# A change to a kernel

A Trainium2 kernel in raw Bass. Each change is traced through the code before it is run; then its result is given, and at the end why.

## The inputs

From the reference program:

~~~python
kernel_name = 'mk_seq_postln_d1_jaxref_r4_0c1eed'
~~~

The reference program's inputs, by name, type and shape:

~~~text
L0_attn_x: float32 [2, 2048, 256]
L0_attn_Wd: float32 [256, 256]
L0_attn_bd: float32 [256]
L0_attn_Wi: float32 [256, 256]
L0_attn_bi: float32 [256]
L0_attn_gamma: float32 [256]
L0_attn_beta: float32 [256]
L0_ffn_Wg: float32 [8, 256]
L0_ffn_routing_bias: float32 [8]
L0_ffn_W1: float32 [8, 682, 256]
L0_ffn_W2: float32 [8, 682, 256]
L0_ffn_W3: float32 [8, 256, 682]
L0_ffn_Ws1: float32 [682, 256]
L0_ffn_Ws2: float32 [682, 256]
L0_ffn_Ws3: float32 [256, 682]
~~~

## The kernel

This version passes the check below. Parts that the changes do not touch are left out, as marked.

~~~python
from contextlib import ExitStack
import numpy as np
import concourse.bass as bass
from concourse import mybir
P = 128
ALU = mybir.AluOpType
ACT = mybir.ActivationFunctionType
F32 = mybir.dt.float32
F16 = mybir.dt.float16
U32 = mybir.dt.uint32
AX_X = mybir.AxisListType.X
I32 = mybir.dt.int32
LN_EPS = 1e-5
TT = 512
JT = TT // P
TB = 256
JB = TB // P
TL = 384
JL = TL // P
XS = 16.0
# ... lines 21 to 25 left out
class Tally:
    def __init__(self, eng, sem, per_turn=0, turn=0):
        self.eng, self.sem, self.base, self.n = eng, sem, turn * per_turn, 0
    def add(self, ins):
        self.n += 1
        return ins.then_inc(self.sem, 1)
    def wait(self):
        self.eng.wait_ge(self.sem, self.base + self.n)
def build(nc, xT, x_tok, small, wpack, out):
    E1 = wpack.shape[0]
    E = E1 - 1
    K = 4
    N, D = x_tok.shape
    B = 2
    H = 682
    FC, REM, KD = dims(H, D)
    NC = FC + 1
    NT = N // P
    NSTEP = N // TT
    AHEAD = 2
    EARLY = NSTEP - AHEAD
# ... lines 47 to 52 left out
    MW = KD * (2 * FC + 1) * P
# ... lines 54 to 61 left out
    Q = 32
    QV = REM - Q
    MIXED = [(0, Q + 2 * QV), (R2, R2 + Q)]
    BIG = 32768.0
    GW = E + K
    CHOSEN = 3.0e38
    PAST = -3.0e38
# ... lines 69 to 75 stand in the diff
    TAIL_BANK = 3
    assert small.shape[1] == SM and KD == 2 and B == 2 and JB == 2 and NG * P < BIG
    assert HVS == 4 and NC == 6
# ... lines 79 to 83 left out
    RW = D + E
    xs = nc.dram_tensor("rows_by_place", [NG * P, RW], F32, kind="Internal").ap()
    xs_values = xs[:, 0:D].bitcast(F16)
    ctx = ExitStack()
    with ctx:
        def sb(name, shape, dt):
            return ctx.enter_context(nc.sbuf_tensor(name, shape, dt))
        def sem(name):
            return ctx.enter_context(nc.semaphore(name))
        sm = sb("sm", [P, SM], F32)
        ident = sb("ident", [P, P], F32)
        tri = sb("tri", [P, P], F16)
        ones = sb("ones", [P, P], F16)
        zeros = sb("zeros", [P, RW], F32)
# ... lines 98 to 100 left out
        y_values = y_rows[:, :, 0:D].bitcast(F16)
        y_hl = y_values.rearrange("p n (s d) -> p n s d", s=2)
        y_weights = y_rows[:, :, D:RW]
        work = sb("work", [P, 13, KD * TT], F32)
        def kt(n):
            return work[:, n, :].rearrange("p (k t) -> p k t", k=KD)
        def jd(n):
# ... lines 108 to 114 stand in the diff
        low_row = sb("low_row", [P, 1], F32)
        low_sign = sb("low_sign", [P, 1], F32)
        start_state = sb("start_state", [P, 1], F32)
        half_beta = sb("half_beta", [P, D], F32)
        stat1 = [sb(f"stat1{b}", [P, JT, 3], F32) for b in range(B)]
        stat2 = [sb(f"stat2{b}", [P, JT, 3], F32) for b in range(B)]
        ve = sb("ve", [P, JT], F32)
        rs1 = [sb(f"rs1{b}", [P, JT], F32) for b in range(B)]
# ... lines 123 to 128 stand in the diff
        top = sb("top", [P, NT, 8], F32)
        best = sb("best", [P, NT, 8], F32)
        ex = sb("ex", [P, NT, E], F32)
        es = sb("es", [P, NT], F32)
        iota_r = sb("iota_r", [P, JB], F32)
        mask_h = sb("mask_h", [P, NT, E], F16)
# ... lines 135 to 148 left out
        wshared = sb("wshared", [P, 2 * (MW + DW)], F16)
# ... lines 150 to 152 left out
        wa, w3 = zip(*[weight_set(f) for f in
                       [work[:, w * SETW:(w + 1) * SETW, :].rearrange("p n f -> p (n f)").bitcast(F16)
                        for w in range(2)] + [wshared]])
        SH = 2
        xb = ([sb(f"xb{n}", [P, 2 * KD, TB], F16) for n in range(2)]
              + [sb(f"xb_odd{n}", [P, 2 * KD, TB], F16) for n in range(2)]
              + [sb(f"xb_tail{n}", [P, 2 * KD, TL], F16) for n in range(2)])
        sil = sb("sil", [P, SLOTS, TL], F32)
        g32 = sb("g32", [P, SLOTS, TL], F32)
# ... lines 162 to 167 stand in the diff
        nstat = [sb(f"nstat{n}", [P, 2 * JT, 3], F32) for n in range(2)]
        nv, nr, na, nb = ([sb(f"{name}{n}", [P, 8], F32) for n in range(2)] for name in ("nv", "nr", "na", "nb"))
        psA = ctx.enter_context(nc.psum_tensor("psA", [P, 4, 512], F32))
        psB = ctx.enter_context(nc.psum_tensor("psB", [P, 2, 512], F32))
        psC = ctx.enter_context(nc.psum_tensor("psC", [P, 2, 512], F32))
        small_loaded = sem("small_loaded")
        first_half_loaded = sem("first_half_loaded")
# ... lines 175 to 181 stand in the diff
        bases_written = sem("bases_written")
        consts_ready = sem("consts_ready")
        pool_steps = sem("pool_steps")
        convert_steps = sem("convert_steps")
        products_ready = sem("products_ready")
# ... lines 187 to 194 left out
        states_ready = sem("states_ready")
# ... lines 196 to 199 left out
        rstd1_ready = sem("rstd1_ready")
        rstd2_ready = sem("rstd2_ready")
        first_normed = sem("first_normed")
# ... lines 203 to 211 stand in the diff
        early_steps = sem("early_steps")
        route_steps = sem("route_steps")
        mask_ready = sem("mask_ready")
# ... lines 215 to 219 left out
        scattered = [[sem(f"scattered{k}_{i}") for i in range(FLIGHT if k == 0 else 2)] for k in range(K)]
# ... lines 221 to 258 left out
        def gated_rows(g, c, r, end, T):
            if isinstance(g, int) and g < 2 or c % SLOTS == 0:
                return g32[r:end, c % SLOTS, 0:T]
            return psC[r:end, c % SLOTS - 1, 0:T]
        block = ctx.enter_context(nc.Block())
        gamma = sm[:, OG:OG + D]
        beta = sm[:, OB:OB + D]
        rb = sm[:, OR:OR + E]
# ... lines 267 to 277 stand in the diff
        UP_PIECES = 4
        def parts_of(w, a, m):
# ... lines 280 to 282 left out
        LOW_ORDER = [*range(0, NSTEP, B), *range(1, NSTEP, B)]
        def low_rank(s):
            return LOW_ORDER.index(s) + 1
        def step_of(n):
            return B * (n % (NT // B) // JT) + n // (NT // B)
        def tok(s):
            return (s % B) * (N // B) + s // B * TT
# ... lines 290 to 312 left out
        def early_slot(i):
            return 4 + (SA - i) % 2
# ... lines 315 to 329 left out
        def blocks_until(eng, e):
            full, odd, first, _ = expert_row(eng, e)
            return eng.snap(eng.snap(first + full) + odd)
        FINISH = [[S1 + q for q in OWN[i]] + list(range(sum(EXTRA[:i]), sum(EXTRA[:i + 1]))) for i in range(S2)]
        LOTS = [i for i in range(S2) if FINISH[i]]
# ... lines 335 to 347 left out
        def _(sp):
            def load_wdi(m):
                sp.dma_start(sm[:, OW + m * HALF:OW + (m + 1) * HALF], small[:, OW + m * HALF:OW + (m + 1) * HALF])\
# ... lines 351 to 353 left out
            def fill_spare():
                sp.wait_ge(consts_ready, NCONST)
                sp.dma_start(xs[spare:NG * P, :].rearrange("(n p) d -> p n d", p=P),
                             zeros[:, :].unsqueeze(1).to_broadcast([P, NG - spare // P, RW])).then_inc(spare_filled, 16)
            def room_for(b):
                if not isinstance(b, int):
                    counted(sp, xb_loaded, LOADS * b)
                    counted(sp, up_ready, NC * (b - 1))
                    return
                if b > 0:
                    sp.wait_ge(xb_loaded, LOADS * b)
                if b > 1:
                    sp.wait_ge(up_ready, NC * (b - 1))
            def load_shared(b, n, J, slot):
                room_for(b)
                for j in range(J):
                    sp.dma_start_transpose(out=xb[slot][:, :, j * P:(j + 1) * P],
                                           in_=one_row(y_values, n + j)).then_inc(xb_loaded, 16)
                if J < JL:
                    sp.sem_inc(xb_loaded, LOADS - 16 * J)
            def load_ahead(i):
# ... lines 375 to 383 stand in the diff
            def fill_residual(s):
                sp.wait_ge(first_normed, s - B + 1)
                if s == B:
                    sp.wait_ge(half_beta_ready, 1)
                sp.dma_start(u[s % B], half_beta[:, :].unsqueeze(1).to_broadcast([P, JT, D]))\
                    .then_inc(u_filled[s % B], 16)
            sp.dma_start(xt[0][:, 1:KD, :], xT[:, 1:KD, 0:TT]).then_inc(xT_loaded[0], 16)
            load_wdi(1)
            sp.dma_start(sm[:, 0:OW], small[:, 0:OW]).then_inc(small_loaded, 16)
# ... lines 393 to 396 left out
            for s in steps:
                if B <= s + 1 < NSTEP:
                    fill_residual(s + 1)
                if s + AHEAD + 1 < NSTEP:
                    load_turned(s + AHEAD + 1)
                if s == 1:
                    fill_spare()
                if s == EARLY:
# ... lines 405 to 407 left out
            sp.wait_ge(blocks_ready, 1)
            def load_rows(T, b, group, slot):
                room_for(SA + b)
                J = T // P
                for j in range(J):
                    r0 = nc.s_assert_within(sp.snap((group + j) * P), 0, (NG - 1) * P)
                    sp.dma_start_transpose(out=xb[slot][:, :, j * P:(j + 1) * P], in_=xs_values[bass.ds(r0, P), :])\
                        .then_inc(xb_loaded, 16)
                if J < JL:
                    sp.sem_inc(xb_loaded, LOADS - 16 * J)
                counted(sp, down_read, SA + b)
                counted(sp, row_weights_loaded, 16 * b + 16)
                r0 = nc.s_assert_within(sp.snap(group * P), 0, (NG - J) * P)
                sp.dma_start(row_weights[slot][:, :, :],
                             xs[bass.ds(r0, T), D:RW].rearrange("(j p) e -> p j e", p=P)).then_inc(row_weights_loaded, 16)
            for e in range(E):
                row = expert_row(sp, e)
                if e < K:
                    for i, landed in enumerate(scattered[e]):
                        sp.wait_ge(landed, 16 * len(range(i, NT, len(scattered[e]))))
                sp.wait_ge(pads_written[e], 16 * JB)
                expert_blocks(sp, e % 2, row, load_rows)
            r = blocks_until(sp, E - 1)
# ... lines 431 to 433 left out
        def _(pool):
            pool.memset(zeros[:, :], 0.0).then_inc(consts_ready, 1)
            pool.memset(ones[:, :], 1.0).then_inc(consts_ready, 1)
            pool.memset(ident[:, :], 0.0).then_inc(bases_written, 1)
# ... lines 438 to 440 left out
            pool.affine_select(out=ident[:, :], in_=ident[:, :], compare_op=ALU.not_equal, fill=1.0, base=0,
                               pattern=[[-1, P]], channel_multiplier=1).then_inc(consts_ready, 1)
            pool.affine_select(out=tri[:, :], in_=tri[:, :], compare_op=ALU.is_gt, fill=0.0, base=0,
                               pattern=[[1, P]], channel_multiplier=-1).then_inc(consts_ready, 1)
            pool.memset(seg[:, :, 0:1], 0.0).then_inc(consts_ready, 1)
# ... lines 446 to 451 stand in the diff
            pool.memset(best[:, :, K:8], PAST).then_inc(consts_ready, 1)
            pool.iota(iota_r[:, :], pattern=[[P, JB]], base=0, channel_multiplier=1,
                      allow_small_or_imprecise_dtypes=True).then_inc(consts_ready, 1)
# ... lines 455 to 460 left out
            pool.wait_ge(consts_ready, NCONST)
            t = Tally(pool, pool_steps)
# ... lines 463 to 468 stand in the diff
            def rstd2(s):
                b = s % B
                pool.wait_ge(moments2_ready, s + 1)
                if s >= B:
                    pool.wait_ge(y_ready, s - B + 1)
                pool.wait_ge(rstd1_ready, s + 1)
                t.add(pool.tensor_scalar(ve[:, :], stat2[b][:, :, 2], 1.0 / D, LN_EPS / 4.0, ALU.mult, ALU.add))
                t.add(pool.tensor_scalar(nm2[:, :], stat2[b][:, :, 1], -1.0, 1.0, ALU.mult, ALU.mult))
                t.wait()
# ... lines 478 to 483 stand in the diff
                pool.dma_start(u[b], x_tok[tok(s):tok(s) + TT, :].rearrange("(j p) d -> p j d", p=P),
                               accum_op=ALU.add).then_inc(x_loaded[b], 16)
            def add_beta(s):
                pool.wait_ge(first_x_loaded[s], 16)
                pool.tensor_tensor(u[s], u[s], half_beta[:, :].unsqueeze(1).to_broadcast([P, JT, D]), ALU.add)\
# ... lines 489 to 507 left out
            pool.wait_ge(states_ready, 1)
            add_beta(0)
            pool.wait_ge(states_ready, 2)
            add_beta(1)
            pool.wait_ge(xT_loaded[0], 32)
            fetch(0)
            for s in steps:
                rstd1(s)
# ... lines 516 to 521 stand in the diff
            def convert_step(t, n, w, i):
                a, m = pieces[i // 2]
                if i == 0:
# ... lines 525 to 533 left out
            def conversion(n):
                return Tally(pool, convert_steps, 3 * len(pieces) + 3, n - 2)
# ... lines 536 to 539 left out
            pool.wait_ge(products_ready, 4 * NSTEP)
            pool.wait_ge(states_turned, 2 * NSTEP)
            pool.wait_ge(first_normed, NSTEP)
# ... lines 543 to 547 left out
            def pad_rows(e):
                for j in range(JB):
                    pool.indirect_dma_start(
                        out=xs, out_offset=bass.IndirectOffsetOnAxis(ap=pad_at[:, e, j:j + 1], axis=0),
                        in_=zeros[:, :], in_offset=None, bounds_check=NG * P - 1, oob_is_err=False)\
                        .then_inc(pads_written[e], 16)
            def scatter_first(beside):
                for n in range(NT):
                    if n % JT == 0:
                        pool.wait_ge(y_low_ready, low_rank(B * (n % (NT // B) // JT) + n // (NT // B)))
# ... lines 558 to 636 left out
            t = Tally(pool, pool_lot_steps)
            for n, lot in enumerate((POOL_LOT, len(LOTS) - 1)):
                m = JB * len(FINISH[LOTS[lot]])
                nstat_, nv_, nr_, na_, nb_ = (row[lot % 2] for row in (nstat, nv, nr, na, nb))
                assert m <= 2 * JT
# ... lines 642 to 649 left out
        def _(act):
            act.dma_start(xt[0][:, 0:1, :], xT[:, 0:1, 0:TT]).then_inc(first_half_loaded, 16)
            act.wait_ge(wdi_loaded[0], 16)
            act.activation(nstat[0][:, 0, 0:1], sm[:, OW:OW + 1], ACT.Sigmoid).then_inc(sigmoid_loaded, 1)
            act.wait_ge(sigmoid_loaded, 1)
            act.wait_ge(small_loaded, 16)
            def acts(s, ms=range(KD)):
                b = s % B
                if s >= B:
                    act.wait_ge(states_ready, 2 * (s - B) + 2)
                for m in ms:
                    act.wait_ge(products_ready, 4 * s + 2 * m + 1)
                    act.activation(dec[b][:, m, :], psA[:, 2 * m, :], ACT.Sigmoid, bias=bd[:, m:m + 1])\
                        .then_inc(products_read, 1)
                    act.wait_ge(products_ready, 4 * s + 2 * m + 2)
                    act.activation(inj[b][:, m, :], psA[:, 2 * m + 1, :], ACT.Identity, bias=bi[:, m:m + 1])\
                        .then_inc(products_read, 1)
            def normed(s):
                b = s % B
                g0 = tok(s) // P
                act.wait_ge(rstd2_ready, s + 1)
                for j in range(JT):
                    last = act.activation(y[:, g0 + j, :], zr[b][:, j, :], ACT.Identity,
                                          scale=rs2[b][:, j:j + 1], bias=nb2[b][:, j:j + 1])
                last.then_inc(y_ready, 1)
# ... lines 675 to 705 stand in the diff
                    act.wait_ge(gated_ready, NC * g + c + 1 - SLOTS + HVS)
                    n = P if c < FC else R2
                    r0 = 0 if c < FC else R2
                    act.activation(sil[r0:r0 + n, c % SLOTS, 0:T], psA[0:n, chunk_bank(c, T), 0:T], ACT.Silu,
                                   scale=1.0 / (XS * WS)).then_inc(silu_ready, 1)
                def high(c):
                    act.wait_ge(gated_ready, NC * g + c + 1 + HVS)
                    n = P if c < FC else R2
                    act.activation(g_hi[0:n, c, 0:T], gated_rows(g, c, 0, n, T), ACT.Copy).then_inc(gated_high_ready, 1)
                    if c == FC:
                        act.wait_ge(gated_high_ready, NC * g + c + 1)
                        act.activation(g_hi[R2 + Q:P, c, 0:T], g_hi[0:Q, c, 0:T], ACT.Copy).then_inc(high_doubled, 1)
# ... lines 718 to 733 left out
            def expert_rows(e, T, b, group, slot):
# ... lines 735 to 739 left out
                for j in range(J):
                    last = act.activation(eb[:, j, :], down_sum(j), ACT.Copy,
                                          scale=row_weights[slot][:, j, e:e + 1])
                last.then_inc(down_read, 1)
# ... lines 744 to 747 left out
            def first_high(i):
                a, m = pieces[i]
                if i == 0:
                    act.wait_ge(weights_loaded, 32)
                    act.wait_ge(states_ready, 2 * NSTEP)
# ... lines 753 to 778 left out
            def norm_groups(lot, part):
# ... lines 780 to 783 left out
                groups = list(enumerate(q * JB + j for q in FINISH[LOTS[lot]] for j in range(JB)))
                if lot == len(LOTS) - 1:
                    groups = groups[:len(groups) // 2]
                for a, n in groups[part:part + 1] if part < BESIDE else groups[part:]:
                    act.activation(y[:, n, :], y[:, n, :], ACT.Identity,
                                   scale=nr[lot % 2][:, a:a + 1], bias=nb[lot % 2][:, a:a + 1])\
# ... lines 790 to 809 left out
            for lot in [n for n, i in enumerate(LOTS) if i >= S2 - 2]:
                for part in range(BESIDE + 1):
                    norm_groups(lot, part)
                store(lot)
            act.wait_ge(out_stored, 16 * stored[0])
# ... lines 815 to 823 stand in the diff
                    if s == 0 and m == 0:
                        pe.wait_ge(first_half_loaded, 16)
                        for w in range(2):
                            pe.matmul(psA[:, w, :], wdi[:, 0, w, 0, :], xt[0][:, 0, :], start=True, stop=False)
                        pe.wait_ge(xT_loaded[0], 16)
                        for w in range(2):
                            for k in range(1, KD):
                                last = pe.matmul(psA[:, w, :], wdi[:, 0, w, k, :], xt[0][:, k, :],
                                                 start=False, stop=(k == KD - 1))
                            last.then_inc(products_ready, 1)
                        continue
                    for w in range(2):
# ... lines 836 to 838 left out
                        for k in range(KD):
                            last = pe.matmul(psA[:, q, :], wdi[:, m, w, k, :], xt[b][:, k, :],
                                             start=(k == 0), stop=(k == KD - 1))
                        last.then_inc(products_ready, 1)
            def states(s):
                b = s % B
                pe.wait_ge(states_ready, 2 * s + 2)
                for h in range(2):
                    if s:
                        pe.wait_ge(states_read, 2 * (s - 1) + h + 1)
                    for j in range(2):
                        for m in range(KD):
                            t0 = (2 * h + j) * P
# ... lines 852 to 876 stand in the diff
                pe.matmul(psC[:, 1, 0:NT * E], tri[:, :], m, start=True, stop=True)
                pe.matmul(psC[:, 1, NT * E:2 * NT * E], ones[:, :], m, start=True, stop=True).then_inc(ranks_ready, 1)
            def up(w, g, chunks, T=TB, slot=0, beside=None):
                W = wa[w][:, :, :].rearrange("p s (k c n) -> p s k c n", k=KD, n=P)
                def side(dst, ci):
                    for k in range(KD):
                        for n, (ws, xs_) in enumerate([(0, 0), (0, 1), (1, 0)]):
                            last = pe.matmul(dst, W[:, ws, k, ci, :], xb[slot][:, KD * xs_ + k, 0:T],
                                             start=(k == 0 and n == 0), stop=(k == KD - 1 and n == 2))
                    return last
                pe.wait_ge(xb_loaded, LOADS * g + LOADS)
                for c in chunks:
                    if T <= TB:
                        before = c - 4 if c >= 4 else (c + 4 if c + 4 < NC else c) - NC
                    else:
                        before = c - 2 if c >= 2 else (-1 if c == 0 else TAIL_BANK - NC)
                    pe.wait_ge(gated_ready, NC * g + before + 1 + HVS)
                    if c == (TAIL_BANK if T <= TB else TAIL_BANK // 2):
                        pe.wait_ge(down_read, g + 1)
                    last = side(psA[:, chunk_bank(c, T), 0:T], 2 * c)
                    if c < FC:
                        last = side(second_product(c, T), 2 * c + 1)
                    last.then_inc(up_ready, 1)
                    if beside:
                        beside(c)
            def down(w, g, T=TB):
                W3 = w3[w][:, :, :].rearrange("p s (c d) -> p s c d", d=D)
                for c in range(NC):
# ... lines 905 to 907 left out
                    for j in range(T // P):
                        o = down_sum(j)
                        if c < FC:
                            for n, (a, ws) in enumerate([(g_hi, 0), (g_hi, 1), (g_lo, 0)]):
                                pe.matmul(o, a[:, c, j * P:(j + 1) * P], W3[:, ws, c, :],
                                          start=(c == 0 and n == 0), stop=False)
                        else:
                            last = pe.matmul(o, g_hi[:, c, j * P:(j + 1) * P], W3[:, 1, c, :], start=False, stop=True)
                last.then_inc(down_ready, 1)
# ... lines 917 to 955 left out
            def expert_turns(w, beside):
# ... lines 957 to 964 left out
                with pe.If_ne(odd_of[w][pe.engine], 0):
                    past = pe.snap(past_of[w], donate=True, min_val=SA, max_val=SA + NR)
                    ffn_block(w, past, TL, 4 + w, beside=beside)
            pe.wait_ge(consts_ready, 2)
            for _ in range(WARM):
                pe.matmul(psC[:, 0, :], ones[:, :], zeros[:, 0:D].bitcast(F16), start=True, stop=True)
            products(0)
# ... lines 972 to 977 stand in the diff
                if s == EARLY:
# ... lines 979 to 1004 stand in the diff
                    pe.wait_ge(blocks_ready, 1)
                    for regs in (first_of[1], past_of[1], odd_of[1]):
# ... lines 1007 to 1012 left out
            for g in range(2, SA):
                ffn_block(SH, g, TL, early_slot(g), beside=read_sizes if g == SA - 1 else None)
# ... lines 1015 to 1025 left out
            for i in range(S1, NS):
                ffn_block(SH, late + (i - S1), slot=late_slot(i))
        @block.vector
        def _(dve):
# ... lines 1030 to 1032 left out
            for flag in (low_row, low_sign):
                dve.memset(flag[Q:R2, :], 1.0).then_inc(rows_marked, 1)
                dve.memset(flag[R2 + Q:P, :], 1.0).then_inc(rows_marked, 1)
            dve.wait_ge(rows_marked, 6)
            for flag, high in ((low_row, 0.0), (low_sign, -1.0)):
                dve.memset(flag[Q:Q + 2 * QV, :], high).then_inc(rows_marked, 1)
            dve.wait_ge(small_loaded, 16)
            dve.wait_ge(consts_ready, NCONST)
            t = Tally(dve, dve_steps)
            def scan(s, m):
# ... lines 1043 to 1046 left out
                before = st[b][:, m, TT - 1:TT] if s >= B else start_state[:, :]
                if s >= B:
                    dve.wait_ge(states_ready, 2 * (s - B) + m + 1)
                dve.tensor_tensor_scan(st[b][:, m, :], dec[b][:, m, :], inj[b][:, m, :], before,
# ... lines 1051 to 1058 stand in the diff
                                       two_groups(psB[:, h, :].rearrange("p (j d) -> p j d", j=JB)))
                ins.then_inc(moments1_ready, 1)
                dve.wait_ge(moments1_ready, s + 1)
                if s >= B:
                    dve.wait_ge(y_ready, s - B + 1)
                for j in range(JT):
                    ins = dve.scalar_tensor_tensor(zr[b][:, j, :], psB[:, j // 2, (j % 2) * D:(j % 2 + 1) * D],
                                                   stat1[b][:, j, 1:2], gamma, ALU.subtract, ALU.mult)
                    if j % 2:
                        ins.then_inc(states_read, 1)
                if s + 1 < NSTEP:
# ... lines 1070 to 1076 left out
                for j in range(JT):
                    ins = dve.scalar_tensor_tensor(zr[b][:, j, :], zr[b][:, j, :], rs1[b][:, j:j + 1], u[b][:, j, :],
                                                   ALU.mult, ALU.add)
                ins.then_inc(first_normed, 1)
                dve.wait_ge(first_normed, s + 1)
                for h in range(2):
                    ins = dve.bn_stats(pair_stats(stat2[b], h), two_groups(zr[b][:, JB * h:JB * (h + 1), :]))
                ins.then_inc(moments2_ready, 1)
            def low_rows(s):
                g0 = tok(s) // P
                dve.wait_ge(y_high_ready, s + 1)
                dve.scalar_tensor_tensor(y_hl[:, g0:g0 + JT, 1, :], y[:, g0:g0 + JT, :], XS,
                                         y_hl[:, g0:g0 + JT, 0, :], ALU.mult, ALU.subtract).then_inc(y_low_ready, 1)
            def low_half(s, h):
                g0 = tok(s) // P + JB * h
                dve.wait_ge(y_high_ready, s + 1)
                ins = dve.scalar_tensor_tensor(y_hl[:, g0:g0 + JB, 1, :], y[:, g0:g0 + JB, :], XS,
                                               y_hl[:, g0:g0 + JB, 0, :], ALU.mult, ALU.subtract)
                if h:
                    ins.then_inc(y_low_ready, 1)
            def shared_low(i):
                a, m = pieces[i]
                hi, lo = parts_of(SH, a, m)
                dve.wait_ge(shared_high_ready, i + 1)
                full = whole(a, m)
                dve.scalar_tensor_tensor(lo, stage[:, a:a + m], WS, hi, ALU.mult, ALU.subtract)\
                    .then_inc(shared_low_ready, 1)
                if full < m:
# ... lines 1105 to 1115 stand in the diff
                for n in range(lo, hi):
                    ins = dve.max(top[:, n, :], gate[:, n, :])
                t.add(ins)
# ... lines 1119 to 1121 left out
            def choose(lo, hi):
                for n in range(lo, hi):
                    ins = dve.match_replace(chosen[:, n, :], best[:, n, :], gate_room[:, n, :], CHOSEN)
                t.add(ins)
            def chosen_early():
                dve.wait_ge(logits_ready, NSTEP - 1)
                largest(0, EARLY_TILES)
                choose(0, EARLY_CHOSEN)
            def chosen_late():
                dve.wait_ge(logits_ready, NSTEP)
# ... lines 1132 to 1136 left out
            def shift():
                dve.tensor_tensor(ex[:, :, :], gate[:, :, :], top[:, :, 0:1].to_broadcast([P, NT, E]), ALU.subtract)\
                    .then_inc(shifted_ready, 1)
            def weigh():
# ... lines 1141 to 1147 left out
                dve.scalar_tensor_tensor(y_weights, ex[:, :, :], 1.0 / WS,
                                         es[:, :].unsqueeze(2).to_broadcast([P, NT, E]), ALU.mult, ALU.mult)\
                    .then_inc(payload_ready, 1)
            def count():
                dve.wait_ge(mask_ready, 1)
                dve.wait_ge(ranks_ready, 1)
                t.add(dve.tensor_copy(tot[:, :, :], psC[:, 1, NT * E:2 * NT * E].rearrange("p (t e) -> p e t", e=E)))
# ... lines 1155 to 1203 left out
            def largest_keys(lo, hi):
                for n in range(lo, hi):
                    ins = dve.max(top[:, n, :], key[:, n, :])
# ... lines 1207 to 1236 left out
            def ffn_block(g, T=TB, beside=None):
                def gated(c):
# ... lines 1239 to 1241 left out
                    src = second_product(c, T) if c < FC else psA[R2:P, chunk_bank(c, T), 0:T]
                    dve.scalar_tensor_tensor(gated_rows(g, c, 0, n, T), src, 1.0 / (XS * WS),
                                             sil[r0:r0 + n, c % SLOTS, 0:T], ALU.mult, ALU.mult).then_inc(gated_ready, 1)
                def low(c):
# ... lines 1246 to 1248 left out
                    else:
                        rows = [(g_hi[R2:R2 + Q, c, 0:T], 0, Q), (g_hi[Q:REM, c, 0:T], Q, REM)]
                    for dst, r, end in rows:
                        last = dve.tensor_tensor(dst, gated_rows(g, c, r, end, T), g_hi[r:end, c, 0:T], ALU.subtract)
                    last.then_inc(gated_low_ready, 1)
# ... lines 1254 to 1262 left out
            def add_shared(g, tiles):
                dve.wait_ge(down_ready, g + 1)
                for j, n in enumerate(tiles):
# ... lines 1266 to 1271 stand in the diff
                first_norm(s)
                if s - 1 in (0, 2):
                    low_rows(s - 1)
                if s + 2 < NSTEP:
# ... lines 1276 to 1282 stand in the diff
            def routed_beside(g):
                def step(c):
                    if g == 0 and c == 1:
# ... lines 1286 to 1318 left out
                        first_low(5)
                return step
# ... lines 1321 to 1327 stand in the diff
            add_shared(0, ahead_tiles(0))
            ffn_block(1, TL, beside=routed_beside(1))
# ... lines 1330 to 1332 left out
            for g in range(2, SA):
                ffn_block(g, TL, beside=routed_beside(g))
# ... lines 1335 to 1338 left out
            t = Tally(dve, norm_steps)
            def moments(lot, pairs, part=0, parts=2 * JT):
                if part == 0 and lot > 1:
                    dve.wait_ge(groups_normed, JB * sum(len(FINISH[i]) for i in LOTS[:lot - 1]))
                for n, q in list(enumerate(pairs))[part:part + parts]:
                    ins = dve.bn_stats(pair_stats(nstat[lot % 2], n), two_groups(y[:, q * JB:(q + 1) * JB, :]))
                return ins
            def inverse(lot, pairs):
# ... lines 1347 to 1356 left out
                for _ in range(3):
# ... lines 1358 to 1375 left out
            for i in range(S2):
                g = r + SA + i
                lot = FINISH[i - 1] if i - 1 in LOTS else None
                def moments_beside(part):
# ... lines 1380 to 1382 left out
                    ins = moments(LOTS.index(i - 1), lot, part, 1)
                    if part < len(lot) - 1:
                        return
                    if LOTS.index(i - 1) == POOL_LOT:
                        ins.then_inc(pool_moments_ready, 1)
                    else:
                        t.add(ins)
# ... lines 1390 to 1397 left out
def pack(a):
    x = np.asarray(a["L0_attn_x"])
    B, T, D = x.shape
    x_tok = np.ascontiguousarray(x.reshape(B * T, D))
    xT = np.ascontiguousarray(x_tok.T.reshape(D // P, P, B * T).transpose(1, 0, 2))
    def cols(v):
        return np.asarray(v).reshape(D // P, P).T
    def rows(m):
        m = np.asarray(m)
        return m.reshape(D // P, P, -1).transpose(1, 0, 2).reshape(P, -1)
    small = np.concatenate(
# ... lines 1409 to 1414 stand in the diff
    W3 = np.concatenate([np.asarray(a["L0_ffn_Ws3"])[None], np.asarray(a["L0_ffn_W3"])])
    E1, H, _ = W1.shape
    FC, REM, KD = dims(H, D)
    up = np.zeros((E1, P, KD, 2 * FC + 1, P), W1.dtype)
    for n, w in enumerate((W1, W2)):
        wt = w.transpose(0, 2, 1).reshape(E1, KD, P, H).transpose(0, 2, 1, 3)
        up[:, :, :, n:2 * FC:2, :] = wt[..., :FC * P].reshape(E1, P, KD, FC, P)
        up[:, :, :, 2 * FC, n * 64:n * 64 + 32] = wt[..., FC * P:FC * P + 32]
        for r in range(32, 32 + 3 * (REM - 32), REM - 32):
            up[:, :, :, 2 * FC, n * 64 + r:n * 64 + r + REM - 32] = wt[..., FC * P + 32:]
    down = np.zeros((E1, P, FC + 1, D), W3.dtype)
# ... lines 1426 to 1431 left out
    wpack = np.concatenate([up.reshape(E1, P, -1), down.reshape(E1, P, -1)], axis=2)
    return {"xT": xT, "x_tok": x_tok, "small": np.ascontiguousarray(small), "wpack": np.ascontiguousarray(wpack)}
# ... lines 1434 to 1444 left out
~~~

## The check

Each version is built for the chip and then run in the instruction-level simulator with its race detector on. The run must end, and the outputs must be finite and agree with the reference within bounds. A version can fail by a data race, a semaphore race, a deadlock, NaN or inf, wrong values, a read of memory that it has not written, or a refusal by the build. The simulator fills memory that was never written with NaN and refuses most reads of bytes that still belong to an earlier tile.

## Change 1, to the kernel above

~~~diff
--- before.py
+++ after.py
@@ -69,7 +69,8 @@
     EARLY_TILES = NT - JT
     EARLY_CHOSEN = 8
     OG, OB, OR, OC, OGW = 0, D, 2 * D, 2 * D + E, 2 * D + E + 4
-    OW = OGW + KD * E
+    OGC = OGW + KD * E
+    OW = OGC + 2 * KD
     SM = OW + 2 * KD * D
     NG = K * N // P + 2 * E
     LOADS = 16 * JL
@@ -108,7 +109,8 @@
             return work[:, n, :].rearrange("p (j d) -> p j d", j=JT)
         xt, dec, inj, st, u, zr = ([v(2 * n + b) for b in range(B)]
                                    for n, v in enumerate((kt, kt, kt, kt, jd, jd)))
-        yT = kt(12)
+        XT = B + 1
+        xt = [*xt, kt(12)]
         SETW = (MW + DW) // (KD * TT) + 1
         assert 2 * SETW <= 10
         neg_half = sb("neg_half", [P, 2 * JT], F32)
@@ -123,6 +125,9 @@
         rs2 = [sb(f"rs2{b}", [P, JT], F32) for b in range(B)]
         nm2 = sb("nm2", [P, JT], F32)
         nb2 = [sb(f"nb2{b}", [P, JT], F32) for b in range(B)]
+        turned_weights = sb("turned_weights", [P, 2, KD, Q], F32)
+        half_beta_cols = sb("half_beta_cols", [P, KD], F32)
+        beta_part = sb("beta_part", [P, 1], F32)
         gate_room = sb("gate_room", [P, NT, GW], F32)
         gate = gate_room[:, :, 0:E]
         chosen = sb("chosen", [P, NT, GW], F32)
@@ -162,6 +167,10 @@
         g_hi = sb("g_hi", [P, NC, TL], F16)
         g_lo = sb("g_lo", [P, FC, TL], F16)
         eb = sb("eb", [P, JL, D], F32)
+        ones32, part_rows = (eb[:, 0, n * P:(n + 1) * P] for n in range(2))
+        parts = eb[:, 1, 0:B * JT * 2 * E].rearrange("p (b t e) -> p b t e", b=B, t=JT)
+        gate_parts = eb[:, 2, 0:3 * JT * E].rearrange("p (n t e) -> p n t e", n=3, t=JT)
+        centred = eb[:, 2, 3 * JT * E:(3 * JT + KD) * E]
         row_weights = ([sb(f"row_weights{n}", [P, JB, E], F32) for n in range(2)]
                        + [sb(f"row_weights_odd{n}", [P, JB, E], F32) for n in range(2)]
                        + [sb(f"row_weights_tail{n}", [P, JL, E], F32) for n in range(2)])
@@ -175,7 +184,7 @@
         wdi_loaded = [sem(f"wdi_loaded{m}") for m in range(KD)]
         sigmoid_loaded = sem("sigmoid_loaded")
         passed = sem("passed")
-        xT_loaded = [sem(f"xT_loaded{b}") for b in range(B)]
+        xT_loaded = [sem(f"xT_loaded{b}") for b in range(B + 1)]
         x_loaded = [sem(f"x_loaded{b}") for b in range(B)]
         first_x_loaded = [sem(f"first_x_loaded{b}") for b in range(B)]
         weights_loaded = sem("weights_loaded")
@@ -203,9 +212,16 @@
         y_ready = sem("y_ready")
         y_high_ready = sem("y_high_ready")
         y_low_ready = sem("y_low_ready")
-        yT_ready = sem("yT_ready")
-        yT_turned = sem("yT_turned")
-        logits_summed = sem("logits_summed")
+        sums_ready = sem("sums_ready")
+        centring_steps = sem("centring_steps")
+        turned_weights_ready = sem("turned_weights_ready")
+        beta_summed = sem("beta_summed")
+        beta_part_ready = sem("beta_part_ready")
+        parts_summed = sem("parts_summed")
+        parts_copied = sem("parts_copied")
+        parts_turned = sem("parts_turned")
+        parts_ready = sem("parts_ready")
+        gate_steps = sem("gate_steps")
         logits_ready = sem("logits_ready")
         shifted_ready = sem("shifted_ready")
         exps_ready = sem("exps_ready")
@@ -267,11 +283,12 @@
         bd = sm[:, OC:OC + 2]
         bi = sm[:, OC + 2:OC + 4]
         wg = sm[:, OGW:OGW + KD * E]
+        gamma_cols = sm[:, OGC:OGC + KD]
+        beta_cols = sm[:, OGC + KD:OGC + 2 * KD]
         HALF = 2 * KD * P
         wdi = sm[:, OW:SM].rearrange("p (m w k e) -> p m w k e", m=KD, w=2, k=KD)
-        NCONST = 13
+        NCONST = 15
         WARM = 10
-        BRIDGE = 6
         steps = range(NSTEP)
         MP = MW // 4
         pieces = [(a * MP, MP) for a in range(4)] + [(MW, DW // 2), (MW + DW // 2, DW // 2)]
@@ -375,9 +392,9 @@
                 sp.wait_ge(y_low_ready, max(low_rank(step_of(n)) for n in range(JL * i, JL * (i + 1))))
                 load_shared(i, JL * i, JL, early_slot(i))
             def load_turned(s):
-                if s >= B:
-                    sp.wait_ge(products_ready, 4 * (s - B) + 4)
-                sp.dma_start(xt[s % B], xT[:, :, tok(s):tok(s) + TT]).then_inc(xT_loaded[s % B], 16)
+                if s >= XT:
+                    sp.wait_ge(parts_summed, s - XT + 1)
+                sp.dma_start(xt[s % XT], xT[:, :, tok(s):tok(s) + TT]).then_inc(xT_loaded[s % XT], 16)
             def load_residual(s):
                 sp.dma_start(u[s], x_tok[tok(s):tok(s) + TT, :].rearrange("(j p) d -> p j d", p=P))\
                     .then_inc(first_x_loaded[s], 16)
@@ -446,6 +463,8 @@
             pool.memset(one8[:, :], 1.0).then_inc(consts_ready, 1)
             pool.memset(neg_half[:, :], -0.5).then_inc(consts_ready, 1)
             pool.memset(start_state[:, :], 0.0).then_inc(consts_ready, 1)
+            pool.memset(ones32[:, :], 1.0).then_inc(consts_ready, 1)
+            pool.memset(turned_weights[:, :, :, :], 0.0).then_inc(consts_ready, 1)
             pool.memset(y_sum[:, :, D:RW], 0.0).then_inc(consts_ready, 1)
             pool.memset(g_hi[:, :, :], 0.0).then_inc(consts_ready, 1)
             pool.memset(gate_room[:, :, E:GW], PAST).then_inc(consts_ready, 1)
@@ -463,6 +482,8 @@
             def rstd1(s):
                 b = s % B
                 pool.wait_ge(moments1_ready, s + 1)
+                if s >= B:
+                    pool.wait_ge(logits_ready, s - B + 1)
                 t.add(pool.tensor_scalar(ve[:, :], stat1[b][:, :, 2], 4.0 / D, 4.0 * LN_EPS, ALU.mult, ALU.add))
                 t.wait()
                 pool.tensor_tensor(rs1[b][:, :], ve[:, :], neg_half[:, 0:JT], ALU.pow).then_inc(rstd1_ready, 1)
@@ -478,6 +499,23 @@
                 t.add(pool.tensor_tensor(rs2[b][:, :], ve[:, :], neg_half[:, 0:JT], ALU.pow))
                 t.wait()
                 pool.tensor_tensor(nb2[b][:, :], nm2[:, :], rs2[b][:, :], ALU.mult).then_inc(rstd2_ready, 1)
+            def logits(s):
+                b, g0 = s % B, tok(s) // P
+                scaled, summed, normed_ = (gate_parts[:, n, :, :] for n in range(3))
+                pool.wait_ge(parts_ready, s + 1)
+                pool.wait_ge(rstd2_ready, s + 1)
+                g = gate_tally
+                g.add(pool.tensor_tensor(scaled, parts[:, b, :, E:2 * E],
+                                         rs1[b][:, :].unsqueeze(2).to_broadcast([P, JT, E]), ALU.mult))
+                g.wait()
+                g.add(pool.tensor_tensor(summed, scaled, parts[:, b, :, 0:E], ALU.add))
+                g.wait()
+                g.add(pool.tensor_tensor(normed_, summed, rs2[b][:, :].unsqueeze(2).to_broadcast([P, JT, E]),
+                                         ALU.mult))
+                g.wait()
+                pool.tensor_tensor(gate[:, g0:g0 + JT, :], normed_, rb.unsqueeze(1).to_broadcast([P, JT, E]),
+                                   ALU.add).then_inc(logits_ready, 1)
+            gate_tally = Tally(pool, gate_steps)
             def add_x(s):
                 b = s % B
                 pool.wait_ge(u_filled[b], 16 * (s // B))
@@ -516,6 +554,7 @@
                 if B <= s + 1 < NSTEP:
                     add_x(s + 1)
                 rstd2(s)
+                logits(s)
                 if s == len(pieces):
                     pool.wait_ge(shared_low_ready, len(pieces) + len(MIXED))
                     fetch(1)
@@ -675,31 +714,45 @@
                 act.wait_ge(y_ready, s + 1)
                 act.activation(y_hl[:, g0:g0 + JT, 0, :], y[:, g0:g0 + JT, :], ACT.Copy, scale=XS)\
                     .then_inc(y_high_ready, 1)
-            def turned(s):
-                act.wait_ge(yT_turned, s + 1)
-                act.activation(yT, psC[:, :, :], ACT.Copy).then_inc(yT_ready, 1)
+            def copy_sums(s):
+                act.wait_ge(parts_summed, s + 1)
+                if s:
+                    act.wait_ge(parts_turned, s)
+                act.activation(part_rows[:, :], psC[:, 0, P * (s % B):P * (s % B + 1)], ACT.Identity,
+                               bias=beta_part[:, 0:1]).then_inc(parts_copied, 1)
+            def copy_parts(s):
+                act.wait_ge(parts_turned, s + 1)
+                if s >= B:
+                    act.wait_ge(logits_ready, s - B + 1)
+                act.activation(parts[:, s % B, :, :],
+                               psC[:, 1, P * (s % B):P * (s % B + 1)]
+                               .rearrange("p (t q) -> p t q", q=Q)[:, :, 0:2 * E], ACT.Copy).then_inc(parts_ready, 1)
             def shared_high(i):
                 a, m = pieces[i]
                 if i == 0:
                     act.wait_ge(weights_loaded, 16)
                 act.activation(parts_of(SH, a, m)[0], stage[:, a:a + m], ACT.Copy, scale=WS)\
                     .then_inc(shared_high_ready, 1)
-            for s in range(AHEAD):
-                acts(s)
+            acts(0)
+            acts(1)
+            act.wait_ge(beta_summed, 1)
+            act.activation(beta_part[:, 0:1], psC[:, 1, 3 * P:3 * P + 1], ACT.Copy).then_inc(beta_part_ready, 1)
+            act.wait_ge(beta_part_ready, 1)
+            copy_sums(0)
             for s in steps:
                 if s:
                     normed(s - 1)
                 if s + AHEAD < NSTEP:
                     acts(s + AHEAD, [0])
-                if s:
-                    turned(s - 1)
+                copy_parts(s)
                 if s + AHEAD < NSTEP:
                     acts(s + AHEAD, [1])
+                if s + 1 < NSTEP:
+                    copy_sums(s + 1)
                 if s < len(pieces):
                     shared_high(s)
             def last_rows():
                 normed(NSTEP - 1)
-                turned(NSTEP - 1)
             def ffn_block(g, T=TB, ahead=None, beside=None):
                 def silu(c):
                     act.wait_ge(up_ready, NC * g + c + 1)
@@ -815,9 +868,9 @@
         @block.tensor
         def _(pe):
             def products(s, ms=range(KD)):
-                b = s % B
+                b = s % XT
                 if s:
-                    pe.wait_ge(xT_loaded[b], 16 * (s // B) + 16)
+                    pe.wait_ge(xT_loaded[b], 16 * (s // XT) + 16)
                 for m in ms:
                     if s == 0:
                         pe.wait_ge(wdi_loaded[m], 16)
@@ -852,25 +905,40 @@
                             last = pe.transpose(psB[:, h, j * D + m * P:j * D + (m + 1) * P],
                                                 st[b][:, m, t0:t0 + P], ident[:, :])
                     last.then_inc(states_turned, 1)
-            def y_turned(s):
-                g0 = tok(s) // P
-                if s:
-                    pe.wait_ge(logits_ready, s)
-                if s >= EARLY - 1:
-                    for _ in range(BRIDGE):
-                        pe.matmul(psC[:, 0, :], ones[:, :], zeros[:, 0:D].bitcast(F16), start=True, stop=True)
-                pe.wait_ge(y_ready, s + 1)
+            def weight_sums():
+                for n in range(2):
+                    if n:
+                        pe.wait_ge(centring_steps, KD + 1)
+                    for k in range(KD):
+                        rhs = centred[:, k * E:(k + 1) * E] if n else wg[:, k * E:(k + 1) * E]
+                        last = pe.matmul(psC[:, 1, 2 * P + n * E:2 * P + (n + 1) * E], ones32[:, :], rhs,
+                                         start=(k == 0), stop=(k == KD - 1))
+                    last.then_inc(sums_ready, 1)
+            def beta_sum():
+                pe.wait_ge(turned_weights_ready, 1)
                 for k in range(KD):
                     for j in range(JT):
-                        last = pe.transpose(psC[:, k, j * P:(j + 1) * P], y[:, g0 + j, k * P:(k + 1) * P], ident[:, :])
-                last.then_inc(yT_turned, 1)
-            def gates(s):
-                pe.wait_ge(yT_ready, s + 1)
-                for j in range(JT):
+                        last = pe.matmul(psC[Q * j:Q * (j + 1), 1, 3 * P:3 * P + 1], turned_weights[:, 0, k, :],
+                                         half_beta_cols[:, k:k + 1], start=(k == 0), stop=(k == KD - 1))
+                last.then_inc(beta_summed, 1)
+            def gate_sums(s):
+                b = s % B
+                pe.wait_ge(states_ready, 2 * s + 2)
+                if s >= B:
+                    pe.wait_ge(parts_copied, s - B + 1)
+                for n, src in enumerate((xt[s % XT], st[b])):
                     for k in range(KD):
-                        last = pe.matmul(psC[:, 0, j * E:(j + 1) * E], yT[:, k, j * P:(j + 1) * P],
-                                         wg[:, k * E:(k + 1) * E], start=(k == 0), stop=(k == KD - 1))
-                last.then_inc(logits_summed, 1)
+                        for j in range(JT):
+                            last = pe.matmul(psC[Q * j:Q * (j + 1), 0, P * b:P * (b + 1)],
+                                             turned_weights[:, n, k, :], src[:, k, j * P:(j + 1) * P],
+                                             start=(n == 0 and k == 0), stop=(n == 1 and k == KD - 1))
+                last.then_inc(parts_summed, 1)
+            def turn_parts(s):
+                pe.wait_ge(parts_copied, s + 1)
+                if s >= B:
+                    pe.wait_ge(parts_ready, s - B + 1)
+                pe.transpose(psC[:, 1, P * (s % B):P * (s % B + 1)], part_rows[:, :], ident[:, :])\
+                    .then_inc(parts_turned, 1)
             def ranks():
                 pe.wait_ge(mask_ready, 1)
                 m = mask_h[:, :, :].rearrange("p t e -> p (t e)")
@@ -972,6 +1040,9 @@
             products(1, [0])
             pe.wait_ge(small_loaded, 16)
             pe.wait_ge(consts_ready, NCONST)
+            weight_sums()
+            beta_sum()
+            gate_sums(0)
             states(0)
             products(1, [1])
             for s in steps:
@@ -979,26 +1050,21 @@
                     pe.wait_ge(products_read, 4 * NSTEP)
                 if s + AHEAD < NSTEP:
                     products(s + AHEAD, [0])
-                if s:
-                    y_turned(s - 1)
+                turn_parts(s)
                 if s + AHEAD < NSTEP:
                     products(s + AHEAD, [1])
                 if s == EARLY:
                     pe.wait_ge(shared_low_ready, UP_PIECES)
-                if s >= EARLY:
-                    up(SH, 0, [s - EARLY], TL, early_slot(0))
-                if s:
-                    gates(s - 1)
+                    up(SH, 0, [0], TL, early_slot(0))
                 if s + 1 < NSTEP:
+                    gate_sums(s + 1)
                     states(s + 1)
-            y_turned(NSTEP - 1)
-            up(SH, 0, [2], TL, early_slot(0))
-            gates(NSTEP - 1)
+            up(SH, 0, [1, 2], TL, early_slot(0))
             up(SH, 0, [3, 4, 5], TL, early_slot(0))
             pe.wait_ge(states_read, 2 * NSTEP)
             pe.wait_ge(shared_low_ready, len(pieces) + len(MIXED))
             down(SH, 0, TL)
-            pe.wait_ge(logits_ready, NSTEP)
+            pe.wait_ge(parts_ready, NSTEP)
             ffn_block(SH, 1, TL, early_slot(1), between=ranks)
             def read_sizes(c):
                 if c == 0:
@@ -1051,8 +1117,8 @@
                                        ALU.mult, ALU.add).then_inc(states_ready, 1)
             def first_norm(s):
                 b = s % B
-                if s >= 2:
-                    logits(s - 2)
+                if s >= B:
+                    dve.wait_ge(logits_ready, s - B + 1)
                 for h in range(2):
                     dve.wait_ge(states_turned, 2 * s + h + 1)
                     ins = dve.bn_stats(pair_stats(stat1[b], h),
@@ -1105,11 +1171,25 @@
                     dve.wait_ge(shared_low_ready, i + 1)
                     for r, end in MIXED:
                         dve.tensor_copy(lo[r:end, full:m], hi[r:end, full:m]).then_inc(shared_low_ready, 1)
-            def logits(s):
-                g0 = tok(s) // P
-                dve.wait_ge(logits_summed, s + 1)
-                dve.tensor_tensor(gate[:, g0:g0 + JT, :], psC[:, 0, 0:JT * E].rearrange("p (t e) -> p t e", e=E),
-                                  rb.unsqueeze(1).to_broadcast([P, JT, E]), ALU.add).then_inc(logits_ready, 1)
+            def centre_first():
+                dve.wait_ge(sums_ready, 1)
+                for k in range(KD):
+                    c.add(dve.scalar_tensor_tensor(turned_weights[:, 0, k, 0:E], psC[:, 1, 2 * P:2 * P + E], -1.0 / D,
+                                                   wg[:, k * E:(k + 1) * E], ALU.mult, ALU.add))
+                c.wait()
+                for k in range(KD):
+                    ins = dve.tensor_scalar(centred[:, k * E:(k + 1) * E], turned_weights[:, 0, k, 0:E],
+                                            gamma_cols[:, k:k + 1], None, ALU.mult)
+                c.add(ins)
+            def centre_second():
+                dve.wait_ge(sums_ready, 2)
+                c.wait()
+                dve.tensor_single_scalar(half_beta_cols[:, :], beta_cols, 0.5, ALU.mult)
+                for k in range(KD):
+                    ins = dve.scalar_tensor_tensor(turned_weights[:, 1, k, E:2 * E], psC[:, 1, 2 * P + E:2 * P + 2 * E],
+                                                   -1.0 / D, centred[:, k * E:(k + 1) * E], ALU.mult, ALU.add)
+                ins.then_inc(turned_weights_ready, 1)
+            c = Tally(dve, centring_steps)
             ngroup, turns, nblock, upto, b_upto, start, limit, tail = (cnt[:, n, :] for n in range(8))
             flat = "p e t -> p (e t)"
             def largest(lo, hi):
@@ -1266,6 +1346,8 @@
                     ins = dve.scalar_tensor_tensor(one(y, n), down_sum(j), 1.0 / WS, one(y, n), ALU.mult, ALU.add)
                 ins.then_inc(down_read, 1)
             t = Tally(dve, dve_steps)
+            centre_first()
+            centre_second()
             for s, m in ((0, 0), (0, 1), (1, 0)):
                 scan(s, m)
             for s in steps:
@@ -1276,7 +1358,6 @@
                     scan(s + 2, 0)
                 if 1 <= s <= len(pieces):
                     shared_low(s - 1)
-            logits(NSTEP - 2)
             early = Tally(dve, early_steps)
             late = Tally(dve, route_steps)
             t = early
@@ -1321,7 +1402,6 @@
             def ahead_tiles(g):
                 return range(JL * g, JL * (g + 1))
             ffn_block(0, TL, beside=routed_beside(0))
-            logits(NSTEP - 1)
             t.wait()
             t = late
             chosen_late()
@@ -1409,6 +1489,7 @@
         [np.broadcast_to(np.asarray(a[f"L0_attn_{n}"])[None], (P, D)) for n in ("gamma", "beta")]
         + [np.broadcast_to(np.asarray(a["L0_ffn_routing_bias"])[None], (P, a["L0_ffn_routing_bias"].shape[0]))]
         + [cols(a["L0_attn_bd"]), cols(a["L0_attn_bi"]), rows(np.asarray(a["L0_ffn_Wg"]).T)]
+        + [cols(a["L0_attn_gamma"]), cols(a["L0_attn_beta"])]
         + [rows(np.asarray(a[f"L0_attn_{n}"])[:, m:m + P]) for m in range(0, D, P) for n in ("Wd", "Wi")], axis=1)
     W1 = np.concatenate([np.asarray(a["L0_ffn_Ws1"])[None], np.asarray(a["L0_ffn_W1"])])
     W2 = np.concatenate([np.asarray(a["L0_ffn_Ws2"])[None], np.asarray(a["L0_ffn_W2"])])
~~~

### Trace

1. Hunks in diff order.
 - Layout: `OGC` adds 2*KD = 4 columns to `sm`, before `OW`.
 - `yT` (work slot 12) becomes a third `xt`, with `XT = 3`.
 - New tensors are `turned_weights` [P,2,2,32], `half_beta_cols` and `beta_part`.
 - `eb` is carved into `ones32`, `part_rows`, `parts`, `gate_parts` and `centred`.
 - Semaphores: three `xT_loaded`, ten new ones, three removed.
 - `NCONST` goes from 13 to 15; `BRIDGE` goes.
 - `load_turned` rotates over 3 slots and waits `parts_summed`.
 - Pool gains two memsets, a wait in `rstd1`, and `logits`.
 - ACT: `turned` becomes `copy_sums` and `copy_parts`; a beta prologue is added.
 - PE: `y_turned` and `gates` become `weight_sums`, `beta_sum`, `gate_sums`, `turn_parts`; the loop and the shared chunks move.
 - DVE: `logits` is replaced by a wait, and `centre_first`/`centre_second` are added.
 - Host packing adds gamma and beta columns.

2. Host layout. `small` now ends Wg, gamma cols, beta cols, then Wd/Wi, which matches `OGW`, `OGC`, `OW`. `sm[:, 0:OW]` is loaded under `small_loaded`, so the new columns arrive with it. PE and DVE wait for 16 there before use. Both `cols` and `rows` put dimension k*128+p at partition p, index k. Closed.

3. Constants. Two added memsets each do `.then_inc(consts_ready, 1)`, and 13+2 = 15.

4. Carving of `eb`, with D = 256. `parts` takes 2*4*2*E = 16E columns; `gate_parts` 12E and `centred` 2E. All fit 256 if E ≤ 16. `psC[:, 1, NT*E:2*NT*E]` in one 512-column bank needs NT*E ≤ 256, and six pieces handled within the loop call for NSTEP of at least 7, so NT is at least 28 and E at most 9. 2E ≤ Q = 32 also holds. `expert_rows` overwrites `eb` only for routed blocks, which depend on the finished gate. Growth is about half a KiB; the full total cannot be formed because allocations are left out.

5. Algebra. `weight_sums` n=0 gives the sum of Wg over D on every partition, and `centre_first` subtracts it over D. `centred` is that times gamma; `centre_second` subtracts its mean. The value formed is rs2*(Wc·x + Wc·beta/2 + rs1*(centred weights)·st) + rb. `zr` is `(st-mean)*gamma*rs1 + u` with u = x + beta/2, then y = (zr-mean)*rs2. Each mean is absorbed by centring and the 0.5 is already in `rs1` (4.0/D). Equal up to fp32 rounding.

6. Placement. Block j writes partitions 32j..32j+31: rows 0..E-1 from x, E..2E-1 from st, the rest zeros from the memset. `beta_part` comes from `turned_weights[:, 0]`, so it is nonzero only in the x rows. After transposing, `"p (t q) -> p t q"` recovers t = j. Correct.

7. Do the four interleaved groups in one bank clear each other? `start=(n == 0 and k == 0)` fires once per j, each in its own quadrant. The Trainium skill (PSUM) says `first_mm` clears the bank on the quadrants written, and that groups in different quadrants are independent. The other half's columns (b) hold a finished group and lose only bits. Output starts 0/32/64/96 with M = 32 are legal column tiles, and all these share one row tile.

8. Setup handshakes on psC bank 1. PE posts `sums_ready` 1; DVE's two reads give `centring_steps` 2, then the scaled product gives 3 = KD+1, which PE awaits before n=1. DVE reads n=1 and posts `turned_weights_ready`; PE awaits it before `beta_sum`. ACT reads column 3P after `beta_summed`. `turn_parts(0)` waits `parts_copied` 1, posted after that read. DVE waits `c.wait()` before reading `turned_weights` and `centred` back, so same-engine reads are guarded. `half_beta_cols` is written ahead of the posting instruction on DVE's strict FIFO queue.

9. Steady bank 0: can PE write one half while ACT reads the other? `gate_sums(s + 1)` follows `turn_parts(s)`, which waits `parts_copied >= s+1`, so `copy_sums(s)` has read. For s=0: gate_sums(1) comes after `parts_copied` 1. No collision.

10. Bank 1: `turn_parts(1)` itself waits only `parts_copied >= 2`, while `copy_parts(0)` reads the same bank. ACT issues copy_parts(0), acts(2,[1]), copy_sums(1); the last posts `parts_copied` 2. The skill gives ScalarE a strict FIFO queue, so the earlier read has ended. For s=7 the same order holds. `ranks` comes after `parts_ready` NSTEP. Closed.

11. SBUF reuse.
 - `part_rows`: `copy_sums(s)` waits `parts_turned >= s`.
 - `parts[b]`: `copy_parts(s)` waits `logits_ready >= s-1`.
 - `st[b]`: scan(s+2,0) follows first_norm(s), which waits `states_turned` 2s+2; PE issues gate_sums(s) before states(s), so it is covered.
 - `xt`: load 3 into slot 0 waits `parts_summed` 1, and products(0) precedes gate_sums(0).
 - The late conversion over `xt`: Pool waits `states_turned` 2*NSTEP. ACT's `first_high` comes after copy_sums of the last step, which saw `parts_summed` NSTEP.

12. Load counts. Loads 0, 3, 6 on slot 0 give 16, 32, 48; products(3) waits 16*(3//3)+16 = 32, products(6) 48. Loads 1 and 2 start at 16 on their own semaphores. The loop begins at load 3, as before; the pre-loop loads are left out. Load 6 waits `parts_summed` 4, so loads on one semaphore do not overlap.

13. Does `pool.wait_ge(xT_loaded[0], 32)` now stall for ever? The second 16 comes from load 3 in SP's iteration 0, after gate_sums(0). That needs scan(0,1), `turned_weights_ready` and Pool's earlier constants, nothing from Pool's loop. Pool then proceeds to `fetch(0)`, which ACT's shared_high(0) awaits. No cycle.

14. Prologue cycle. ACT's acts(1) needs products(1,[1]), issued after gate_sums(0) and states(0). gate_sums(0) needs scan(0,1), which needs only acts(0). beta and copy_sums(0) follow acts(1); turn_parts(0) follows that. products(2,[0]) needs acts(0)'s bank reads only. It runs.

15. Middle trip, s=4. PE: products(6,[0]), turn_parts(4), products(6,[1]), gate_sums(5), states(5). ACT: normed(3), acts(6,[0]), copy_parts(4), acts(6,[1]), copy_sums(5), shared_high(4). Pool: rstd1(4), add_x(5), rstd2(4), logits(4). DVE's first_norm(4) waits logits(2). rstd1(4) sits behind logits(3), which needs copy_parts(3), turn_parts(3) and gate_sums(3), all from states older than step 4. Load 6 needs gate_sums(3). No backward edge.

16. Last trips with NSTEP = 8. At s=6 PE waits `products_read` 32; acts(7,[1]) was in ACT's trip 5. Chunk 0 needs four shared pieces, done by DVE's trip 4 or so. At s=7 turn_parts(7) runs before chunks 1 and 2, so logits(7) does not depend on the FFN. `chosen_early` needs 7 and `chosen_late` 8. Chunk 2 waits `gated_ready` 5, from DVE's ffn_block(0). The initial increments of `gated_ready` and `down_read` are left out; chunks 1 and 2 are only later than before.

17. Pool `logits`. It reads SBUF only. Each dependent op has `g.wait()`; `rs1`, `rs2` are fixed by `rstd2_ready`. `gate` tiles g0..g0+3 are disjoint from those DVE reads early (0..27; step 7 is 28..31). In reuse of `normed_`, later Pool counts are awaited before the rewrite, and each core keeps its own partitions.

18. Weighing. No fault was found. The riskiest access is `turn_parts(s + 1)` into bank 1 beside `copy_parts(s)`, closed by `pe.wait_ge(parts_copied, s + 1)` with ACT's order. Residual risk lies in rounding that could flip a near-tied expert choice, in left-out allocations and in left-out initial increments. The forecast is a pass.

Verdict before the run: it passes the check (chance of passing: 82 in 100).

### Result

The version passed the check.

## Why change 1 passed

A near version read memory that it had not written, or went out of bounds:

~~~text
RuntimeError: Attempt to read data for psum tensor psC (id: 3) accessed memory that's partially uninitialized
~~~

From that version to this one:

~~~diff
--- before.py
+++ after.py
@@ -126,5 +126,5 @@
         nm2 = sb("nm2", [P, JT], F32)
         nb2 = [sb(f"nb2{b}", [P, JT], F32) for b in range(B)]
-        turned_weights = sb("turned_weights", [P, 2, KD, 2 * E], F32)
+        turned_weights = sb("turned_weights", [P, 2, KD, Q], F32)
         half_beta_cols = sb("half_beta_cols", [P, KD], F32)
         beta_part = sb("beta_part", [P, 1], F32)
@@ -919,5 +919,5 @@
                 for k in range(KD):
                     for j in range(JT):
-                        last = pe.matmul(psC[Q * j:Q * j + 2 * E, 1, 3 * P:3 * P + 1], turned_weights[:, 0, k, :],
+                        last = pe.matmul(psC[Q * j:Q * (j + 1), 1, 3 * P:3 * P + 1], turned_weights[:, 0, k, :],
                                          half_beta_cols[:, k:k + 1], start=(k == 0), stop=(k == KD - 1))
                 last.then_inc(beta_summed, 1)
@@ -930,5 +930,5 @@
                     for k in range(KD):
                         for j in range(JT):
-                            last = pe.matmul(psC[Q * j:Q * j + 2 * E, 0, P * b:P * (b + 1)],
+                            last = pe.matmul(psC[Q * j:Q * (j + 1), 0, P * b:P * (b + 1)],
                                              turned_weights[:, n, k, :], src[:, k, j * P:(j + 1) * P],
                                              start=(n == 0 and k == 0), stop=(n == 1 and k == KD - 1))
~~~

The fragile place is the read of all 128 partitions of `psC` after four narrow matmul groups. ACT reads `psC[:, 1, 3 * P:3 * P + 1]` into `beta_part`. Each group must therefore fill its whole quadrant. It does: the output is `psC[Q * j:Q * (j + 1), ...]`, so j = 0..3 covers 0-31, 32-63, 64-95 and 96-127. The weights `[P, 2, KD, Q]` are zeroed by `pool.memset(turned_weights[:, :, :, :], 0.0)`, so the spare columns write zeros.

In the near version the weights were `2 * E` wide and wrote only `Q * j:Q * j + 2 * E`. That left the rest of every quadrant in that bank 1 column with no write shown. The message says `psC` was "partially uninitialized", which fits. It names no instruction; the beta read is likely the one. `copy_sums` also reads all partitions, but of bank 0, which the `WARM` matmuls had already written in full: `psC[:, 0, :]` from `ones` and `zeros`.

The deciding rule is the simulator's, as the check and the message give it: every byte that a read like ACT's here covers must have been written. The lines that order the rest also hold: `parts_copied`, `parts_turned`, `parts_ready` and `logits_ready` separate each reuse of `psC`, `part_rows` and `parts` in the loop over `steps`. What the near version would do on a chip is not run.

The trace in hindsight. Step 6 decided it: "Block j writes partitions 32j..32j+31", with the rest zeros. It did not tie this to the full-partition ACT read, and step 18 chose the ordering of `turn_parts` as riskiest.

Step 14 is false twice. scan(0,1) "needs only acts(0)": on DVE it follows `centre_first()` and `centre_second()`, which wait for `sums_ready` 1 and 2. products(2,[0]) "needs acts(0)'s bank reads only": it waits for `products_read` 5 and 6, which acts(1) posts, and for `xT_loaded[2]` at 16.

Step 16: chunks 1 and 2 "are only later than before": chunk 2 formerly followed `y_turned(NSTEP - 1)`, with its wait for `y_ready` NSTEP, which is gone.

Step 16 also says that logits(7) "does not depend on the FFN": PE issues chunk 0, `up(SH, 0, [0], TL, early_slot(0))`, at `s == EARLY`, ahead of the last `gate_sums` and `turn_parts`, so logits(7) stands behind that chunk and its waits.

Steps 16 and 17 took NSTEP = 8, which follows from `L0_attn_x` [2, 2048, 256] and `TT = 512`. The run settles rounding, allocation and the left-out initial increments for the simulator.

To carry over. When small matmul groups are packed into PSUM quadrants and then read over all partitions, check that each group's output fills its 32 partitions, padding the weights with written zeros, or that an earlier write covered the rest of that bank's columns.
